# Five chunks instead of six prepared up front, with a third chunk on the late path and the start-up and schedule order of all engines retuned

A Trainium2 kernel in raw Bass, reviewed for correctness before it was run.

## The reference

~~~python
import numpy as np
import jax
import jax.numpy as jnp
def _softmax(x, axis=-1):
    return jax.nn.softmax(x, axis=axis)
def _gelu(x):
    return jax.nn.gelu(x, approximate=True)
def _silu(x):
    return jax.nn.silu(x)
def _sigmoid(x):
    return jax.nn.sigmoid(x)
def _layernorm(x, axis=-1, eps=1e-05):
    m = jnp.mean(x, axis=axis, keepdims=True)
    v = jnp.var(x, axis=axis, keepdims=True)
    return (x - m) / jnp.sqrt(v + eps)
def _scatter_add(tgt, idx, src, axis=0):
    return tgt.at[idx].add(src)
def _segment_sum(src, seg, n):
    return jax.ops.segment_sum(src, seg, n)
kernel_name = 'mk_adj_preln_d1_adj_r2_1dba7e'
def setup_inputs(seed: int=0):
    np.random.seed(seed)
    _w = jnp.asarray
    def _rec_inputs():
        import jax
        import jax.numpy as jnp
        _gk = jax.random.key(seed)
        x = -0.0002928 + 1 * jax.random.normal(jax.random.fold_in(_gk, 1), (4096, 256), jnp.float32)
        _a = jax.random.bernoulli(jax.random.fold_in(_gk, 2), 0.000488281, (4096, 4096))
        _a = jnp.logical_or(_a, jnp.swapaxes(_a, -1, -2))
        _a = jnp.logical_or(_a, jnp.eye(4096, dtype=bool))
        _af = _a.astype(jnp.float32)
        _af = _af * jax.random.uniform(jax.random.fold_in(_gk, 3), (4096, 4096), jnp.float32, 0.05, 1)
        adj = _af
        return (x, adj)
    x, adj = _rec_inputs()
    def _L0_gnn_setup():
        import jax, jax.numpy as jnp
        import numpy as np
        N = 4096
        DIN = 256
        DOUT = 256
        key = jax.random.key(seed)
        k1, k2, k3 = jax.random.split(key, 3)
        x = jax.random.normal(k1, (N, DIN), dtype=jnp.float32)
        adj = jax.random.uniform(k2, (N, N), dtype=jnp.float32)
        W = jax.random.normal(k3, (DIN, DOUT), dtype=jnp.float32) * (1.0 / np.sqrt(DIN))
        b = jnp.zeros((DOUT,), dtype=jnp.float32)
        return {'x': x, 'adj': adj, 'W': W, 'b': b}
    _L0_gnn_all = _L0_gnn_setup()
    _L0_gnn_in = {k: v for k, v in _L0_gnn_all.items() if k in ('W', 'b')}
    del _L0_gnn_all
    return {'x': x, 'adj': adj, 'L0_gnn_W': _L0_gnn_in['W'], 'L0_gnn_b': _L0_gnn_in['b']}
def reference(x, adj, L0_gnn_W, L0_gnn_b):
    import jax
    import jax.numpy as jnp
    def _L0_gnn_ref(x, adj, W, b):
        import jax, jax.numpy as jnp
        import numpy as np
        N = 4096
        DIN = 256
        DOUT = 256
        rowsum = adj.sum(axis=1)
        d_inv_sqrt = jnp.where(rowsum > 0, rowsum ** (-0.5), 0.0)
        normalized_adj = d_inv_sqrt[:, None] * adj * d_inv_sqrt[None, :]
        support = normalized_adj @ x
        out = support @ W + b
        return jax.nn.relu(out)
    h = jnp.maximum(_layernorm(x, axis=-1), 0.0)
    x = x + _L0_gnn_ref(h, adj, L0_gnn_W, L0_gnn_b)
    return x
_drawn_inputs = setup_inputs
def setup_inputs(seed=0):
    import zlib
    import numpy as np
    out = dict(_drawn_inputs(seed))
    spreads = {'L0_gnn_b': (0.0, 0.1)}
    factors = {}
    for name, (base, spread) in spreads.items():
        noise = np.random.default_rng([zlib.crc32(name.encode()), seed]).standard_normal(out[name].shape)
        drawn = base * np.exp(spread * noise) if base else spread * noise
        out[name] = jnp.asarray(drawn.astype(out[name].dtype))
    for name, factor in factors.items():
        out[name] = (out[name] * factor).astype(out[name].dtype)
    return out
~~~

## The kernel before

This version passed the check below.

Parts that the change does not touch are left out, as marked.

~~~python
from contextlib import ExitStack
import numpy as np
import concourse.bass as bass
from concourse import mybir
ALU = mybir.AluOpType
ACT = mybir.ActivationFunctionType
F32 = mybir.dt.float32
F32R = mybir.dt.float32r
P = 128
DMA = 16
EPS = 1e-5
TINY = float(np.finfo(np.float32).tiny)
PW = 512
BW = PW // P
SLOT = 4
WIDTHS = [2] * 14 + [4]
NP = 8
NB = 32
STEPS = len(WIDTHS)
LAST = STEPS - 1
FIRST = [sum(WIDTHS[:k]) for k in range(STEPS)]
NARROW = [w == 2 for w in WIDTHS]
RAW = 7
NC = NB // BW
AHEAD = 6
MADE_IN = {6: 7, 7: 9}
LOADING = {k - 4: c for c, k in MADE_IN.items()}
MEASURING = {k - 3: c for c, k in MADE_IN.items()}
SAVING = {k - 2: c for c, k in MADE_IN.items()}
SPREADING = {k - 1: c for c, k in MADE_IN.items()}
SHIFTING = {k: c for c, k in MADE_IN.items()}
PROJECTING = {k + 1: c for c, k in MADE_IN.items()}
EARLY = 4
HELD = 2
QUICK = 6
FIRST_PART = 4
WARM = 16
FILL = 4
OWN = 3
OFF_BY_GPSIMD = (3, 4, 5)
AT_ONCE = {0: 1, 1: 2}
def panel_order(k):
    return list(range(HELD, NP)) + list(range(HELD)) if k in (0, LAST) else list(range(NP))
def slot_table():
    table = []
    for k, width in enumerate(WIDTHS):
        n = SLOT // width
        order = panel_order(k)
        for q in range(NP // n):
            table.append((k, q, order[q * n:(q + 1) * n]))
    return table
SLOTS = slot_table()
BASE = [next(g for g, slot in enumerate(SLOTS) if slot[0] == k) for k in range(STEPS)]
def nat_table():
    table, m = [], EARLY
    for g in range(len(SLOTS)):
        end = min(EARLY + min(2 * (g + 1), g + 4) + max(0, g - 20) // 6, 2 * NB)
        table.append(range(m, end))
        m = end
    return table
NATS = nat_table()
def summed_in(j):
    return next((g for g in range(len(SLOTS)) if 2 * j + 1 in NATS[g]), 0)
def scale_slots():
    table = {}
    for g, (k, q, _) in enumerate(SLOTS):
        for m in NATS[g]:
            if m % 2 and m // 2 >= RAW * BW:
                last = BASE[LAST] - 1
                table.setdefault(min(g + 2, last), []).append(m // 2)
    return table
MADE = scale_slots()
def slot_done(g):
    k, q, panels = SLOTS[g]
    return NP * k + (q + 1) * len(panels) if g >= 0 else 0
def pieces(g):
    return sum(2 if NARROW[k] else 1 for k, _, _ in SLOTS[:g + 1]) if g >= 0 else 0
def at_least(eng, sem, value):
    if value > 0:
        eng.wait_ge(sem, value)
def build(nc, x, x_late, x_t, adj, adj_t, w, b, means_dram, d_dram, out):
    N, D = adj.shape[0], w.shape[2]
    FD = D // P
    HALF = N // 2
    LN = 4
    LA = 4
    RING = 3
    ROT = 2
    LX = 4
    adj_rows = adj.rearrange("(p j) (c k) -> j c p k", p=P, k=HALF)
    with ExitStack() as ctx:
        def sb(name, shape, dt=F32):
            return ctx.enter_context(nc.sbuf_tensor(name, shape, dt))
        def ps(name, shape):
            return ctx.enter_context(nc.psum_tensor(name, shape, F32))
        def sem(name):
            return ctx.enter_context(nc.semaphore(name))
# ... lines 98 to 104 left out
        minus_half = sb("minus_half", [P, BW])
        stats = sb("stats", [P, NB, 6])
        moments = sb("moments", [P, OWN * BW, 2])
        mean2 = sb("mean2", [P, BW])
        mean_dif = sb("mean_dif", [P, BW])
# ... lines 110 to 112 left out
        var = sb("var", [P, BW])
        minus_mean = sb("minus_mean", [P, NB])
        rstd = sb("rstd", [P, NB])
        part = sb("part", [P, NB, 2])
        row_sum = sb("row_sum", [P, NB])
        row_safe = sb("row_safe", [P, NB])
        row_pos = sb("row_pos", [P, NB])
        row_pow = sb("row_pow", [P, NB])
        d = sb("d", [P, NB])
        s = sb("s", [P, NB])
        G = sb("G", [P, NB, 2, D], F32R)
        acc = sb("acc", [P, NP - HELD, FD, PW])
# ... lines 125 to 138 left out
        def h(c):
            flat = acc[:, c, :, :].rearrange("p f r -> p (f r)") if c < AHEAD else turned[c % 2][:, :]
            return flat.rearrange("p (t f) -> p t f", f=D)
        def d_row(i):
# ... lines 143 to 202 left out
        def use(key, pair, signal, count):
            uses[key] = (pair, over[pair])
            over[pair] = (signal, count)
        for c in range(AHEAD):
            if c in AT_ONCE:
                for pair in range(ROT):
                    use(("turn", c, pair), pair, hT_ready, c + 1)
            elif c < FIRST_PART:
                use(("turn", c), c % ROT, hT_ready, c + 1)
            else:
                use(("turn", c), c % ROT, hT_parts_ready, parts_count(c))
        gathered = 0
        for k in range(STEPS):
            for pos, i in enumerate(panel_order(k)):
                if pos == 0 and k in PROJECTING:
                    c = PROJECTING[k]
                    signal, count = (raw_ready, c + 1) if c < RAW else (hW_ready, c - RAW + 1)
                    use(("project", c), gathered % ROT, signal, count)
                if i >= HELD:
# ... lines 222 to 229 left out
        def chunk_product(c):
            return held[c % HELD] if c < AHEAD else pair_of(("project", c))
        def G_count(j):
            return j - RAW * BW + 1
# ... lines 234 to 237 left out
        def _(sp):
            def load_x(c):
                if c >= AHEAD:
                    sp.wait_ge(hW_done, min(c - 1, AHEAD))
                    at_least(sp, hT_parts_ready, parts_count(c - 2))
                sp.dma_start(h(c), x[c]).then_inc(x_landed[c], DMA)
            def save_mean(c):
                sp.wait_ge(mean_ready, c - OWN + 1)
                sp.dma_start(means_dram[c - AHEAD], minus_mean[:, c * BW:(c + 1) * BW]).then_inc(mean_saved, DMA)
                sp.dma_start(hT(c), x_late[c - AHEAD]).then_inc(x_late_landed, DMA)
            def spread_mean(c):
                n = c - AHEAD
                sp.wait_ge(mean_saved, DMA * (n + 1))
                at_least(sp, shifted, FD * n)
                row = means_dram[n].rearrange("p t -> (p t)").rearrange("(o r) -> o r", o=1)
                sp.dma_start(mean_row[:, :], row.to_broadcast([P, PW])).then_inc(mean_row_landed, DMA)
            def save_d():
                sp.wait_ge(s_ready, NB)
                sp.dma_start(d_dram, d[:, :]).then_inc(d_saved, DMA)
            def spread_d():
                sp.wait_ge(d_saved, DMA)
                row = d_dram.rearrange("p j -> (p j)").rearrange("(o r) -> o r", o=1)
                for e in range(2):
                    half = row[:, e * HALF:(e + 1) * HALF]
                    sp.dma_start(nat[e][:, :], half.to_broadcast([P, HALF])).then_inc(d_row_landed[e], DMA)
            def load_nat(m):
                if m >= LN:
                    wait_summed(sp, m - LN)
                sp.dma_start(nat[m % LN][:, :], adj_rows[m // 2, m % 2]).then_inc(nat_landed[m % LN], DMA)
            def load_slot(g):
                at_least(sp, lo_ready, pieces(g - LA))
                sp.dma_start(at[g % LA][:, :, :], adj_t[g]).then_inc(at_landed[g % LA], DMA)
            half = BW // 2
            sp.dma_start(h(0)[:, 0:half, :], x[0][:, 0:half, :]).then_inc(x_first, DMA)
            sp.dma_start(w_sb[:, :, :], w).then_inc(w_landed, DMA)
            sp.dma_start(h(0)[:, half:BW, :], x[0][:, half:BW, :]).then_inc(x_landed[0], DMA)
            load_x(1)
            for c in range(2, AHEAD):
                load_x(c)
                load_nat(c - 2)
            load_slot(0)
            load_slot(1)
            sp.dma_start(b_sb[:, :], b).then_inc(b_landed, DMA)
            order = panel_order(LAST)
            for g, (k, q, _) in enumerate(SLOTS):
                if k == LAST and q == 1:
                    wait_summed(sp, 2 * NB - 1)
                    sp.wait_ge(G_ready, G_count(NB - 1))
                    for pos in range(LX):
                        sp.dma_start(x_out(pos), x_t[order[pos]]).then_inc(x_out_landed[pos], DMA)
                if g == BASE[LAST]:
                    spread_d()
                if q == 0 and k in LOADING:
                    load_x(LOADING[k])
                if q == 1 and k in SAVING:
                    save_mean(SAVING[k])
                if q == 1 and k in SPREADING:
                    spread_mean(SPREADING[k])
                for m in NATS[g]:
                    load_nat(m)
                if g == 0:
                    load_slot(2)
                if g + 3 < len(SLOTS):
                    load_slot(g + 3)
                if g == BASE[LAST] - 1:
# ... lines 303 to 313 left out
            for e in range(LX):
                pieces_stored = len(range(e, NP, LX)) + (FD - 1 if e == (NP - 1) % LX else 0)
                sp.wait_ge(stored[e], DMA * pieces_stored)
        @block.scalar
        def _(act):
            def sum_nat(m):
                act.wait_ge(nat_landed[m % LN], DMA * (m // LN + 1))
                nc.scalar.activation(nat[m % LN][:, :], nat[m % LN][:, :], ACT.Copy,
                                     accum_out=part[:, m // 2, m % 2:m % 2 + 1]).then_inc(nat_summed, 1)
            def round_tile(g, c):
                j = FIRST[SLOTS[g][0]] + c
                if c == 0:
# ... lines 326 to 328 left out
                nc.scalar.activation(hi[g % RING][:, 2 * c:2 * c + 2, :], at[g % LA][:, 2 * c:2 * c + 2, :],
                                     ACT.Copy, scale=s[:, j:j + 1]).then_inc(hi_ready, 1)
            def round_slot(g):
                if NARROW[SLOTS[g][0]]:
                    for c in range(2):
                        round_tile(g, c)
                    return
                act.wait_ge(at_landed[g % LA], DMA * (g // LA + 1))
                at_least(act, panel_done, slot_done(g - RING))
                nc.scalar.copy(hi[g % RING][:, :, :], at[g % LA][:, :, :]).then_inc(hi_ready, 1)
            def take_turned(c):
                act.wait_ge(h_turned, c + 1)
                at_least(act, hW_done, c - 1)
                pair = pair_of(("turn", c))
                if c in OFF_BY_GPSIMD:
                    nc.scalar.activation(hT(c), pair[:, :, :], ACT.Relu).then_inc(hT_ready, 1)
                else:
                    nc.scalar.copy(hT(c), pair[:, :, :]).then_inc(hT_ready, 1)
            def take_part(c, t):
                last = t + AT_ONCE[c] == BW
                if last:
                    act.wait_ge(h_turned, c + 1)
                else:
                    act.wait_ge(part_turned, part_before(c, t))
                columns = slice(t * P, (t + AT_ONCE[c]) * P)
                nc.scalar.copy(hT(c)[:, :, columns], pair_of_part(c, t)[:, :, columns]
                               ).then_inc(hT_ready if last else part_hT_ready, 1)
            def round_w():
                act.wait_ge(w_landed, DMA)
                nc.scalar.copy(w_hi[:, :, :], w_sb[:, :, :]).then_inc(w_hi_made, 1)
            def take_high(c):
                act.wait_ge(h_turned, c + 1)
                nc.scalar.activation(hT_part(c, 0), pair_of(("turn", c))[:, :, :], ACT.Relu).then_inc(hT_hi_made, 1)
            def rectify_h(c):
                act.wait_ge(shifted, FD * (c - AHEAD + 1))
                nc.scalar.activation(hT_part(c, 0), hT(c), ACT.Relu).then_inc(hT_hi_made, 1)
            def round_raw(c):
                act.wait_ge(hW_done, c + 1)
                nc.scalar.copy(G[:, BW * c:BW * (c + 1), 0, :],
                               chunk_product(c)[:, :, :].rearrange("p a (t f) -> p (a t) f", f=D)
                               ).then_inc(raw_hi_made, 1)
            def take_product(c):
                act.wait_ge(hW_done, c + 1)
                nc.scalar.copy(hW(c), chunk_product(c)[:, :, :].rearrange("p a (t f) -> p (a t) f", f=D)
                               ).then_inc(hW_ready, 1)
            def rectify(pos):
                act.wait_ge(scaled, pos + 1)
                for f in range(FD):
                    nc.scalar.activation(total(pos)[:, f, :], total(pos)[:, f, :], ACT.Relu,
                                         bias=b_sb[:, f:f + 1]).then_inc(rectified, 1)
            def add_b(pos):
                act.wait_ge(x_out_landed[pos % LX], DMA * (pos // LX + 1))
                for f in range(FD):
                    nc.scalar.activation(x_out(pos)[:, f, :], x_out(pos)[:, f, :], ACT.Identity,
                                         bias=b_sb[:, f:f + 1]).then_inc(b_added, 1)
            for t in range(BW):
                take_part(0, t)
            take_part(1, 0)
            take_part(1, 2)
            round_w()
            for c in range(AHEAD - 2):
                round_raw(c)
                if c < 2:
                    sum_nat(c)
                if c + 2 < FIRST_PART:
                    take_turned(c + 2)
                else:
                    take_high(c + 2)
                if c >= 2:
                    sum_nat(c)
            round_tile(0, 0)
            round_raw(AHEAD - 2)
            round_tile(0, 1)
            round_slot(1)
            round_raw(AHEAD - 1)
            for g, (k, q, _) in enumerate(SLOTS):
                if g + 2 < len(SLOTS):
                    round_slot(g + 2)
                if q == 0 and k in PROJECTING:
                    if PROJECTING[k] < RAW:
                        round_raw(PROJECTING[k])
                    else:
                        take_product(PROJECTING[k])
                if q == 1 and k in SHIFTING:
                    rectify_h(SHIFTING[k])
                for m in NATS[g]:
                    sum_nat(m)
                if k == LAST:
                    if q == 0:
                        act.wait_ge(b_landed, DMA)
                    elif q - 1 < QUICK:
                        rectify(q - 1)
                    if q >= QUICK:
                        add_b(q)
        @block.gpsimd
        def _(pool):
            step = [0]
            def then(ins):
# ... lines 427 to 433 left out
            def means_of(c):
# ... lines 435 to 438 left out
                nc.gpsimd.tensor_scalar(minus_mean[:, tiles], mean2[:, :], -0.5, None,
                                        ALU.mult).then_inc(mean_ready, 1)
                pool.wait_ge(mean_ready, c - OWN + 1)
            def rstd_of(c):
                tiles = slice(c * BW, (c + 1) * BW)
                if c < OWN:
                    pool.wait_ge(moments_made, tiles.stop)
                    then(nc.gpsimd.tensor_scalar(var[:, :], moments[:, tiles, 1], EPS, None, ALU.add))
# ... lines 447 to 449 left out
                then(nc.gpsimd.tensor_tensor(out=mean_dif[:, :], in0=stats[:, tiles, 1], in1=stats[:, tiles, 4],
                                             op=ALU.subtract))
                then(nc.gpsimd.tensor_tensor(out=m2[:, :], in0=stats[:, tiles, 2], in1=stats[:, tiles, 5],
                                             op=ALU.add))
# ... lines 454 to 459 left out
                                        op=ALU.pow).then_inc(rstd_ready, 1)
            def scale_of(j):
                one = slice(j, j + 1)
                wait_summed(pool, 2 * j + 1)
                then(nc.gpsimd.tensor_tensor(out=row_sum[:, one], in0=part[:, j, 0:1], in1=part[:, j, 1:2],
                                             op=ALU.add))
                nc.gpsimd.tensor_scalar(row_pos[:, one], row_sum[:, one], 0.0, None, ALU.is_gt)
                then(nc.gpsimd.tensor_scalar(row_safe[:, one], row_sum[:, one], TINY, None, ALU.max))
                then(nc.gpsimd.tensor_tensor(out=row_pow[:, one], in0=row_safe[:, one], in1=minus_half[:, 0:1],
                                             op=ALU.pow))
                then(nc.gpsimd.tensor_tensor(out=d[:, one], in0=row_pow[:, one], in1=row_pos[:, one], op=ALU.mult))
                pool.wait_ge(rstd_ready, j // BW + 1)
                nc.gpsimd.tensor_tensor(out=s[:, one], in0=d[:, one], in1=rstd[:, one],
                                        op=ALU.mult).then_inc(s_ready, 1)
            def take_means_off(c):
                tiles = slice(c * BW, (c + 1) * BW)
                means = minus_mean[:, tiles].rearrange("p (t o) -> p t o", o=1).to_broadcast([P, BW, D])
                nc.gpsimd.tensor_tensor(out=h(c), in0=h(c), in1=means, op=ALU.add).then_inc(h_ready, BW)
            rstd_of(0)
            for c in OFF_BY_GPSIMD:
                means_of(c)
                take_means_off(c)
            scale_of(0)
            rstd_of(1)
            scale_of(1)
            for j in range(2, NB):
                k = SLOTS[summed_in(j) - 1][0]
                if k in MEASURING and SLOTS[summed_in(j - 1) - 1][0] < k:
                    means_of(MEASURING[k])
                    rstd_of(MEASURING[k])
                scale_of(j)
                if j < AHEAD:
                    rstd_of(j)
            pool.wait_ge(b_landed, DMA)
            nc.gpsimd.tensor_scalar(minus_b[:, :], b_sb[:, :], -1.0, None, ALU.mult).then_inc(minus_b_made, 1)
        @block.vector
        def _(dve):
            def take_stats(c, tiles=range(BW)):
                for t in tiles:
                    if c == 0 and t == 0:
                        dve.wait_ge(x_first, DMA)
                    if t == (BW // 2 if c == 0 else 0):
                        dve.wait_ge(x_landed[c], DMA)
                    nc.vector.bn_stats(stats[:, c * BW + t, :], h(c)[:, t, :]).then_inc(stats_made, 1)
            def measure_and_centre(c, tiles):
                take_stats(c, tiles)
                for t in tiles:
                    j = BW * c + t
                    dve.wait_ge(stats_made, j + 1)
                    nc.vector.bn_aggr(moments[:, j, :], stats[:, j, :]).then_inc(moments_made, 1)
                for t in tiles:
                    j = BW * c + t
                    dve.wait_ge(moments_made, j + 1)
                    nc.vector.tensor_scalar(h(c)[:, t, :], h(c)[:, t, :], moments[:, j, 0:1], 0.0,
                                            ALU.subtract, ALU.max).then_inc(h_ready, 1)
            def rest_of_raw(c):
                dve.wait_ge(raw_hi_made, c + 1)
                tiles = slice(BW * c, BW * (c + 1))
                nc.vector.tensor_tensor(out=G[:, tiles, 1, :],
                                        in0=chunk_product(c)[:, :, :].rearrange("p a (t f) -> p (a t) f", f=D),
                                        in1=G[:, tiles, 0, :].bitcast(F32), op=ALU.subtract).then_inc(raw_ready, 1)
            def rest_of_w():
                dve.wait_ge(w_hi_made, 1)
                nc.vector.tensor_tensor(out=w_lo[:, :, :], in0=w_sb[:, :, :], in1=w_hi[:, :, :].bitcast(F32),
                                        op=ALU.subtract).then_inc(w_parts_ready, 1)
            def rest_of_turned(c):
                dve.wait_ge(hT_hi_made, parts_count(c))
                nc.vector.scalar_tensor_tensor(out=hT_part(c, 1), in0=pair_of(("turn", c))[:, :, :], scalar=0.0,
                                               in1=hT_part(c, 0).bitcast(F32), op0=ALU.max,
                                               op1=ALU.subtract).then_inc(hT_parts_ready, 1)
            def shift(c):
                n = c - AHEAD
                dve.wait_ge(x_late_landed, DMA * (n + 1))
                dve.wait_ge(mean_row_landed, DMA * (n + 1))
# ... lines 534 to 537 left out
            def rest_of_h(c):
                dve.wait_ge(hT_hi_made, parts_count(c))
                nc.vector.scalar_tensor_tensor(out=hT_part(c, 1), in0=hT(c), scalar=0.0,
                                               in1=hT_part(c, 0).bitcast(F32), op0=ALU.max,
                                               op1=ALU.subtract).then_inc(hT_parts_ready, 1)
            def make_G(j):
                c = j // BW
# ... lines 545 to 549 left out
                nc.vector.scalar_tensor_tensor(out=G[:, j, 1, :], in0=own, scalar=s[:, j:j + 1],
                                               in1=G[:, j, 0, :].bitcast(F32), op0=ALU.mult,
                                               op1=ALU.subtract).then_inc(G_ready, 1)
            def subtract(g, c=0):
                k = SLOTS[g][0]
                dve.wait_ge(hi_ready, pieces(g - 1) + c + 1)
                at_least(dve, panel_done, slot_done(g - RING))
                if NARROW[k]:
                    j = FIRST[k] + c
                    tiles = slice(2 * c, 2 * c + 2)
                    nc.vector.scalar_tensor_tensor(out=lo[g % RING][:, tiles, :], in0=at[g % LA][:, tiles, :],
                                                   scalar=s[:, j:j + 1], in1=hi[g % RING][:, tiles, :].bitcast(F32),
                                                   op0=ALU.mult, op1=ALU.subtract).then_inc(lo_ready, 1)
                else:
                    nc.vector.tensor_tensor(out=lo[g % RING][:, :, :], in0=at[g % LA][:, :, :],
                                            in1=hi[g % RING][:, :, :].bitcast(F32),
                                            op=ALU.subtract).then_inc(lo_ready, 1)
            def gather(k, pos):
                i = panel_order(k)[pos]
# ... lines 569 to 573 left out
                if k == 0:
                    nc.vector.tensor_copy(own, pair[:, :, :]).then_inc(taken, 1)
                else:
                    dve.wait_ge(taken, (NP - HELD) * (k - 1) + i - HELD + 1)
                    nc.vector.tensor_tensor(out=own, in0=pair[:, :, :], in1=own, op=ALU.add).then_inc(taken, 1)
            def scale_rows(pos):
                i = panel_order(LAST)[pos]
                dve.wait_ge(d_row_landed[i * PW // HALF], DMA)
                if i < HELD:
                    dve.wait_ge(out_ready, pos - (NP - HELD) + 1)
                    if pos < NP - 1:
                        dve.wait_ge(panel_done, NP * LAST + pos + 1)
                else:
                    dve.wait_ge(taken, (NP - HELD) * LAST + i - HELD + 1)
                if pos < NP - 1:
                    whole = held[i] if i < HELD else total(pos)
                    row = d_row(i).rearrange("q (o r) -> q o r", o=1).to_broadcast([P, FD, PW])
                    nc.vector.tensor_tensor(out=total(pos), in0=whole[:, :, :], in1=row,
# ... lines 592 to 601 left out
                                        op=ALU.add).then_inc(out_ready, 1)
            def finish(pos, f):
                if pos == QUICK and f == 0:
                    dve.wait_ge(minus_b_made, 1)
                dve.wait_ge(scaled, pos + 1 + (f if pos == NP - 1 else 0))
                dve.wait_ge(b_added, FD * (pos - QUICK) + f + 1)
                last = nc.vector.scalar_tensor_tensor(out=x_out(pos)[:, f, :], in0=total(pos)[:, f, :],
                                                      scalar=minus_b[:, f:f + 1], in1=x_out(pos)[:, f, :],
                                                      op0=ALU.max, op1=ALU.add)
                if f == FD - 1 or pos == NP - 1:
                    last.then_inc(out_ready, 1)
            nc.vector.memset(mean_row[:, 0:P], 0.0).then_inc(zeros_made, 1)
            first, second = range(BW // 2), range(BW // 2, BW)
            for t in first:
                measure_and_centre(0, range(t, t + 1))
            measure_and_centre(0, second)
            for c in range(1, OWN):
                measure_and_centre(c, first)
                measure_and_centre(c, second)
            for c in range(OWN, AHEAD):
                take_stats(c)
                if c == AHEAD - 1:
                    rest_of_w()
                rest_of_raw(c - 3)
            rest_of_turned(AHEAD - 2)
            rest_of_raw(AHEAD - 3)
            rest_of_turned(AHEAD - 1)
            subtract(0, 0)
            rest_of_raw(AHEAD - 2)
            subtract(0, 1)
            subtract(1, 0)
            piece = 3
            for g, (k, q, panels) in enumerate(SLOTS):
                if NARROW[k] and NARROW[SLOTS[g + 2][0]]:
                    for p in range(2):
                        gather(k, 2 * q + p)
                        if (g, p) == (2, 1):
                            rest_of_raw(AHEAD - 1)
                        upto = 2 * g + p + (4 if g < 3 else 5)
                        for n in range(piece, upto):
                            subtract(n // 2, n % 2)
                        piece = upto
                elif NARROW[k]:
                    for p in range(2):
                        gather(k, 2 * q + p)
                    subtract(g + 2)
                elif g + 2 < len(SLOTS):
                    subtract(g + 2)
                if q == 0 and k in PROJECTING and PROJECTING[k] < RAW:
                    rest_of_raw(PROJECTING[k])
                if q == 0 and k in MEASURING:
                    take_stats(MEASURING[k])
                if q == 0 and k in SHIFTING:
                    shift(SHIFTING[k])
                if q == 2 and k in SHIFTING:
                    rest_of_h(SHIFTING[k])
                for j in MADE.get(g, ()):
                    make_G(j)
                if k == LAST:
                    if 1 <= q <= QUICK:
                        add_x(q - 1)
                    gather(k, q)
                    scale_rows(q)
                    for f in range(FD):
                        if q == NP - 1:
                            scale_last(f)
# ... lines 668 to 670 left out
        def _(pe):
# ... lines 672 to 675 left out
            def turn_tile(c, t, into):
# ... lines 677 to 680 left out
                return mm
            def turn(c):
                pair_free(("turn", c))
                for t in range(BW):
                    mm = turn_tile(c, t, pair_of(("turn", c)))
                mm.then_inc(h_turned, 1)
            def turn_part(c, t):
                if c == 1 and t > 0:
                    pe.wait_ge(hT_ready, 1)
                else:
                    at_least(pe, part_hT_ready, part_before(c, t) - (2 if c == 0 else 1))
                for tile in range(t, t + AT_ONCE[c]):
                    mm = turn_tile(c, tile, pair_of_part(c, t))
                mm.then_inc(h_turned if t + AT_ONCE[c] == BW else part_turned, 1)
            def project(c, tiles=range(BW)):
                half = BW // 2
                if tiles[0] == 0:
                    at_least(pe, raw_ready, c - 1)
                for tile in tiles:
# ... lines 700 to 702 left out
                    elif tile % AT_ONCE[c] == 0:
                        if tile + AT_ONCE[c] == BW:
                            pe.wait_ge(hT_ready, c + 1)
                        else:
                            pe.wait_ge(part_hT_ready, part_before(c, tile))
                    own = chunk_product(c)[:, tile // half, tile % half * D:(tile % half + 1) * D]
                    for f in range(FD):
                        mm = nc.tensor.matmul(own, hT(c)[:, f, tile * P:(tile + 1) * P], w_sb[:, f, :],
                                              start=(f == 0), stop=(f == FD - 1))
                if tiles[-1] == BW - 1:
                    mm.then_inc(hW_done, 1)
            def project_parts(c):
                if c < AHEAD:
                    at_least(pe, raw_ready, c - 1)
                else:
                    pair_free(("project", c))
                pe.wait_ge(w_parts_ready, 1)
                pe.wait_ge(hT_parts_ready, parts_count(c))
                half = BW // 2
                for tile in range(BW):
                    own = chunk_product(c)[:, tile // half, tile % half * D:(tile % half + 1) * D]
                    rows = slice(tile * P, (tile + 1) * P)
                    for f in range(FD):
# ... lines 726 to 730 left out
            def multiply(k, pos, i, g, p, only=None):
                if only is not None and only > 0:
                    into = pair_of(("panel", k, i))
                elif i < HELD:
                    into = held[i]
                    if k == 0:
                        pe.wait_ge(raw_ready, AHEAD - (AHEAD - 1 - i) % HELD)
                else:
                    into = pair_of(("panel", k, i))
                    pair_free(("panel", k, i))
                n = len(SLOTS[g][2])
                outer = [(c, f) for f in range(FD) for c in range(WIDTHS[k])] if (k, pos) == (LAST, NP - 1) else \
                    [(c, f) for c in range(WIDTHS[k]) for f in range(FD) if only in (None, c)]
                for c, f in outer:
# ... lines 745 to 749 left out
                    if f == 0 and pos == 0:
                        if j < RAW * BW:
                            pe.wait_ge(raw_ready, j // BW + 1)
                        else:
                            pe.wait_ge(G_ready, G_count(j))
                    begins = c == 0 and (i >= HELD or k == 0)
# ... lines 756 to 762 left out
                    if (pos, c, f) == (0, 0, FD - 1) and k in PROJECTING:
                        project_parts(PROJECTING[k])
                if (k, pos) != (LAST, NP - 1) and only in (None, WIDTHS[k] - 1):
                    mm.then_inc(panel_done, 1)
            zeros = mean_row[:, 0:P]
            pe.wait_ge(zeros_made, 1)
            for _ in range(WARM):
                nc.tensor.matmul(moved[1][:, 0, 0:P], zeros, zeros, start=True, stop=True)
            pe.wait_ge(consts_made, 1)
            turn_part(0, 0)
            for _ in range(FILL):
                nc.tensor.matmul(moved[1][:, 0, 0:P], zeros, zeros, start=True, stop=True)
            turn_part(0, 1)
            pe.wait_ge(w_landed, DMA)
            project(0, range(1))
            turn_part(0, 2)
            project(0, range(1, 2))
            turn_part(0, 3)
            project(0, range(2, 3))
            turn_part(1, 0)
            project(0, range(3, 4))
            turn_part(1, 2)
            for c, n in ((1, 3), (2, 2), (3, 1)):
                if n:
                    project(c, range(n))
                turn(c + 1)
                project(c, range(n, BW))
            turn(5)
            project_parts(4)
            project_parts(5)
            for g, (k, q, panels) in enumerate(SLOTS):
                if g == 0:
                    for c in range(WIDTHS[k]):
                        for p, i in enumerate(panels):
                            multiply(k, p, i, g, p, c)
                    continue
                for p, i in enumerate(panels):
                    pos = q * len(panels) + p
                    multiply(k, pos, i, g, p)
def kernel(**inputs):
    import concourse.bacc as bacc
    from concourse.bass_utils import run_bass_kernel_spmd
    x, adj, w, b = (np.asarray(inputs[name]) for name in ("x", "adj", "L0_gnn_W", "L0_gnn_b"))
    n, dim = x.shape
    blocks = adj.reshape(NP, PW, P, NB)
    slots = [blocks[panels, :, :, FIRST[k]:FIRST[k] + WIDTHS[k]].transpose(2, 3, 0, 1).reshape(P, SLOT, PW)
             for k, _, panels in SLOTS]
    arrays = {
        "in_x": np.ascontiguousarray(x.reshape(P, NP, BW, dim).transpose(1, 0, 2, 3)),
        "in_x_late": np.ascontiguousarray(x.reshape(P, NP, BW, dim // P, P)[:, AHEAD:].transpose(1, 4, 3, 2, 0)
                                          .reshape(NP - AHEAD, P, dim // P, PW)),
        "in_x_t": np.ascontiguousarray(x.reshape(NP, PW, dim // P, P).transpose(0, 3, 2, 1)),
        "in_adj": np.ascontiguousarray(adj),
        "in_adj_t": np.ascontiguousarray(np.stack(slots)),
# ... lines 817 to 820 left out
    args = [nc.dram_tensor(name, a.shape, mybir.dt.from_np(a.dtype), kind="ExternalInput").ap()
            for name, a in arrays.items()]
    means_dram = nc.dram_tensor("means_dram", (NP - AHEAD, P, BW), F32).ap()
    d_dram = nc.dram_tensor("d_dram", (P, NB), F32).ap()
    out = nc.dram_tensor("out", arrays["in_x_t"].shape, F32, kind="ExternalOutput").ap()
# ... lines 826 to 829 left out
~~~

## The change

The change shortens the start of the kernel by preparing five row chunks of x before the main loop instead of six. Chunk 5 joins chunks 6 and 7 on the late path: its statistics are taken mid-loop, its transposed copy is loaded from DRAM, and its projection is slipped in between panel products. Work before the first panel is reordered so that both scaled slots 0 and 1 are rounded and subtracted early. The warm-up matmuls, the row-sum load table and the GpSimd scale order are retuned to match.

~~~diff
--- before.py
+++ after.py
@@ -21,10 +21,10 @@
 FIRST = [sum(WIDTHS[:k]) for k in range(STEPS)]
 NARROW = [w == 2 for w in WIDTHS]
 RAW = 7
 NC = NB // BW
-AHEAD = 6
-MADE_IN = {6: 7, 7: 9}
+AHEAD = 5
+MADE_IN = {5: 5, 6: 8, 7: 11}
 LOADING = {k - 4: c for c, k in MADE_IN.items()}
 MEASURING = {k - 3: c for c, k in MADE_IN.items()}
 SAVING = {k - 2: c for c, k in MADE_IN.items()}
 SPREADING = {k - 1: c for c, k in MADE_IN.items()}
@@ -33,12 +33,12 @@
 EARLY = 4
 HELD = 2
 QUICK = 6
 FIRST_PART = 4
-WARM = 16
-FILL = 4
+WARM = 8
+FILL = 1
 OWN = 3
-OFF_BY_GPSIMD = (3, 4, 5)
+OFF_BY_GPSIMD = (3, 4)
 AT_ONCE = {0: 1, 1: 2}
 def panel_order(k):
     return list(range(HELD, NP)) + list(range(HELD)) if k in (0, LAST) else list(range(NP))
 def slot_table():
@@ -53,9 +53,10 @@
 BASE = [next(g for g, slot in enumerate(SLOTS) if slot[0] == k) for k in range(STEPS)]
 def nat_table():
     table, m = [], EARLY
     for g in range(len(SLOTS)):
-        end = min(EARLY + min(2 * (g + 1), g + 4) + max(0, g - 20) // 6, 2 * NB)
+        lead = 3 if g < 4 else 4
+        end = min(EARLY + min(2 * (g + 1), g + lead) + max(0, g - 20) // 6, 2 * NB)
         table.append(range(m, end))
         m = end
     return table
 NATS = nat_table()
@@ -268,14 +269,15 @@
                 at_least(sp, lo_ready, pieces(g - LA))
                 sp.dma_start(at[g % LA][:, :, :], adj_t[g]).then_inc(at_landed[g % LA], DMA)
             half = BW // 2
             sp.dma_start(h(0)[:, 0:half, :], x[0][:, 0:half, :]).then_inc(x_first, DMA)
+            sp.dma_start(h(0)[:, half:BW, :], x[0][:, half:BW, :]).then_inc(x_landed[0], DMA)
             sp.dma_start(w_sb[:, :, :], w).then_inc(w_landed, DMA)
-            sp.dma_start(h(0)[:, half:BW, :], x[0][:, half:BW, :]).then_inc(x_landed[0], DMA)
             load_x(1)
             for c in range(2, AHEAD):
                 load_x(c)
                 load_nat(c - 2)
+            load_nat(EARLY - 1)
             load_slot(0)
             load_slot(1)
             sp.dma_start(b_sb[:, :], b).then_inc(b_landed, DMA)
             order = panel_order(LAST)
@@ -386,21 +388,22 @@
             take_part(1, 0)
             take_part(1, 2)
             round_w()
             for c in range(AHEAD - 2):
+                if c == 2:
+                    sum_nat(2)
                 round_raw(c)
                 if c < 2:
                     sum_nat(c)
                 if c + 2 < FIRST_PART:
                     take_turned(c + 2)
                 else:
                     take_high(c + 2)
-                if c >= 2:
-                    sum_nat(c)
-            round_tile(0, 0)
+                if c == 2:
+                    sum_nat(3)
+            round_slot(0)
+            round_slot(1)
             round_raw(AHEAD - 2)
-            round_tile(0, 1)
-            round_slot(1)
             round_raw(AHEAD - 1)
             for g, (k, q, _) in enumerate(SLOTS):
                 if g + 2 < len(SLOTS):
                     round_slot(g + 2)
@@ -480,17 +483,18 @@
                 means_of(c)
                 take_means_off(c)
             scale_of(0)
             rstd_of(1)
+            rstd_of(2)
             scale_of(1)
             for j in range(2, NB):
                 k = SLOTS[summed_in(j) - 1][0]
                 if k in MEASURING and SLOTS[summed_in(j - 1) - 1][0] < k:
                     means_of(MEASURING[k])
                     rstd_of(MEASURING[k])
                 scale_of(j)
-                if j < AHEAD:
-                    rstd_of(j)
+                if OWN <= j - 2 < AHEAD:
+                    rstd_of(j - 2)
             pool.wait_ge(b_landed, DMA)
             nc.gpsimd.tensor_scalar(minus_b[:, :], b_sb[:, :], -1.0, None, ALU.mult).then_inc(minus_b_made, 1)
         @block.vector
         def _(dve):
@@ -622,26 +626,24 @@
                 take_stats(c)
                 if c == AHEAD - 1:
                     rest_of_w()
                 rest_of_raw(c - 3)
-            rest_of_turned(AHEAD - 2)
             rest_of_raw(AHEAD - 3)
             rest_of_turned(AHEAD - 1)
-            subtract(0, 0)
+            for n in range(4):
+                subtract(n // 2, n % 2)
             rest_of_raw(AHEAD - 2)
-            subtract(0, 1)
-            subtract(1, 0)
-            piece = 3
+            piece = 4
             for g, (k, q, panels) in enumerate(SLOTS):
                 if NARROW[k] and NARROW[SLOTS[g + 2][0]]:
                     for p in range(2):
                         gather(k, 2 * q + p)
-                        if (g, p) == (2, 1):
+                        if (g, p) == (2, 0):
                             rest_of_raw(AHEAD - 1)
-                        upto = 2 * g + p + (4 if g < 3 else 5)
-                        for n in range(piece, upto):
+                            continue
+                        for n in range(piece, 2 * g + p + 5):
                             subtract(n // 2, n % 2)
-                        piece = upto
+                        piece = 2 * g + p + 5
                 elif NARROW[k]:
                     for p in range(2):
                         gather(k, 2 * q + p)
                     subtract(g + 2)
@@ -786,11 +788,9 @@
                 if n:
                     project(c, range(n))
                 turn(c + 1)
                 project(c, range(n, BW))
-            turn(5)
             project_parts(4)
-            project_parts(5)
             for g, (k, q, panels) in enumerate(SLOTS):
                 if g == 0:
                     for c in range(WIDTHS[k]):
                         for p, i in enumerate(panels):
~~~

## The check

The check is the build for the chip, then a run in the instruction-level simulator with its race detector on. The run must end, and the outputs must be finite and agree with the reference within bounds. The ways it can end:

A. it passes
B. a data race: two accesses to the same memory (SBUF, PSUM or DRAM) that nothing orders, a PSUM bank conflict among them
C. a semaphore race: a wait that different increments can meet, or an increment or clear that is not ordered with a wait and can change what the wait sees
D. deadlock or hang: instructions wait on each other for ever, whether the build finds the cycle, the simulator stops, or the run times out
E. NaN or inf turns up in an output or on the way
F. wrong values: finite, but they differ from the reference by more than the check allows
G. a read of memory that was never written or still holds another tile's data, or an access out of bounds
H. the build refuses the kernel: no space, an operand or instruction that the hardware rules do not allow, or a check of the builder such as low-precision accumulation
I. the chip stops the program with an error

## The review, before the run

**Derived tables.** With `MADE_IN = {5: 5, 6: 8, 7: 11}` the late steps are:
- LOADING 1, 4, 7
- MEASURING 2, 5, 8
- SAVING 3, 6, 9
- SPREADING 4, 7, 10
- SHIFTING 5, 8, 11
- PROJECTING 6, 9, 12

Chunk 5 feeds tiles 20–23 (steps 10 and 11), chunk 6 feeds steps 12 and 13, and chunk 7 feeds step 14. Every projection comes early enough.

**GpSimd order.** `scale_of(j)` waits `rstd_ready >= j // BW + 1` on its own engine, so a late `rstd_of` would hang. Chunks 0–2 come first, chunks 3 and 4 at j=5 and 6. Under the new `NATS`, the measuring test fires once each at j=8, 14 and 21. These precede j=20, 24 and 28, so there is no hang. The stats they need come from DVE at slots 8, 20 and 32, and DVE gets there using only scales already made.

**Row sums.** `NATS` ends run 6, 8, 9, 10, 12, 13 and so on, finishing at slot 51. ACT rounds slot 4k at iteration 4k-2 and needs sum 4k+3. That sum is made at iteration 4k-3 or earlier (k=1: iteration 1; k=2: iteration 4). `load_nat(EARLY - 1)` supplies the fourth early load. ACT sums 0, 1, 2, 3 in order.

**raw_ready.** DVE calls `rest_of_raw` for 0, 1, 2, 3, then 4 at `(g, p) == (2, 0)`, then 5 and 6 in steps 6 and 9, so counts match chunk numbers. PE's `AHEAD - (AHEAD - 1 - i) % HELD` gives 5 for held[0] (chunk 4) and 4 for held[1] (chunk 3). Both are reached before slot 3 needs them.

**Subtract pieces.** Pieces 0–3 are done up front, then 4, 5, 6, 7. None follows (2,0), and 8 and 9 follow (2,1). After that there is one per panel, ending at 112 = pieces(55). Nothing is skipped or repeated.

**PSUM pairs.** Pair 0 last holds turn 4 (`hT_parts_ready` 1) and pair 1 holds turn 3 (`hT_ready` 4). The first panels wait on those. Project 5 takes pair 0, and the next user of that pair waits on `raw_ready` 6.

**turned[].**
- `load_x(5)` waits `hW_done` 4, so project(3) has read turned[1].
- `load_x(6)` waits `hW_done` 5.
- `load_x(7)` waits `hW_done` min(6,5)=5 and `hT_parts_ready` 2. Since `rest_of_h(5)` follows `rectify_h(5)`, both readers of turned[1] are done.

**Shared late semaphores.** SP issues x_late(6) at slot 25. By then `load_slot(27)` has waited for pieces(23), which DVE produces after `shift(5)`, so the earlier x_late has landed. Slot 37 is ordered the same way. `mean_row` is guarded by `shifted`.

**Start-up cycle.** PE's project_parts(4) needs `rest_of_raw(2)` and `rest_of_turned(4)`, both ahead of the four subtracts. `round_slot(0)` needs `scale_of(1)`, whose sums 2 and 3 are already in ACT's stream. No cycle found.

**Chunk 7.** `make_G(28)` falls at slot 48, the slot in which chunk 7 is projected. PE needs nothing later than DVE slot 47, ACT takes the product after `round_slot(50)`, and DVE then proceeds. It is tight but not circular.

**Shapes.** `x_late` and `means_dram` both scale with `NP - AHEAD` = 3.

**Least trusted place.** `rstd_of(1)` is now followed directly by `rstd_of(2)`. The final pow of the first appears to read the single `var` buffer. The first instruction of the second overwrites `var` after waiting only on `moments_made`. Earlier, `scale_of` calls with their `then` waits stood between such pairs.

This is a write after a read on one in-order engine. The Trainium skill's GPSIMD reference says each core works through its own 16 partitions instruction by instruction, so the values are safe. A detector that demands a semaphore even here would report a race. The visible code proves that same-engine reads after writes get waits.

The unseen `hT_part` placement is the second doubt. The `min(c - 1, AHEAD)` wait suggests the helpers were written for more late chunks.

A 0.61, B 0.25, C 0.03, D 0.05, E 0.01, F 0.02, G 0.01, H 0.02, I 0.00

Forecast: A

## The result

The version failed with a data race.

~~~text
RaceCondition: Single-core race (core 0)
WRITE(var) without proper synchronization with prior op READ(var) which is Pool instruction #24, but this WRITE is only synchronized with Pool instructions through #23.
Prior Instruction I-970 :  PL TensorTensor wait:S[pool_step]>=10 out=[dt.float32@rstd_set+4:[[32, 128], [1, 4]]] in=[dt.float32@var_set:[[4, 128], [1, 4]], dt.float32@minus_half_set:[[4, 128], [1, 4]]] op=AluOpType.pow  update:S[rstd_ready]++1
Current Instruction I-972 :  PL TensorScalarPtr wait:S[moments_made]>=12 out=[dt.float32@var_set:[[4, 128], [1, 4]]] in=[dt.float32@moments_set+17:[[24, 128], [2, 4]], 0.00001] op0=AluOpType.add reverse0=False op1=AluOpType.bypass reverse1=False apply_transpose=False is_tensor_scalar_addr=False is_scalar_tensor_tensor=False is_tensor_tensor_scan=False negate_second_output=False  update:S[pool_step]++1
~~~

## The repair

A later version passed the same check. Against the failing version:

~~~diff
--- before.py
+++ after.py
@@ -438,18 +438,19 @@
                 tiles = slice(c * BW, (c + 1) * BW)
                 pool.wait_ge(stats_made, tiles.stop)
                 then(nc.gpsimd.tensor_tensor(out=mean2[:, :], in0=stats[:, tiles, 1], in1=stats[:, tiles, 4],
                                              op=ALU.add))
                 nc.gpsimd.tensor_scalar(minus_mean[:, tiles], mean2[:, :], -0.5, None,
                                         ALU.mult).then_inc(mean_ready, 1)
                 pool.wait_ge(mean_ready, c - OWN + 1)
             def rstd_of(c):
                 tiles = slice(c * BW, (c + 1) * BW)
+                at_least(pool, rstd_ready, c)
                 if c < OWN:
                     pool.wait_ge(moments_made, tiles.stop)
                     then(nc.gpsimd.tensor_scalar(var[:, :], moments[:, tiles, 1], EPS, None, ALU.add))
                     nc.gpsimd.tensor_tensor(out=rstd[:, tiles], in0=var[:, :], in1=minus_half[:, :],
                                             op=ALU.pow).then_inc(rstd_ready, 1)
                     return
                 then(nc.gpsimd.tensor_tensor(out=mean_dif[:, :], in0=stats[:, tiles, 1], in1=stats[:, tiles, 4],
                                              op=ALU.subtract))
                 then(nc.gpsimd.tensor_tensor(out=m2[:, :], in0=stats[:, tiles, 2], in1=stats[:, tiles, 5],
~~~

## Why

**The lines.** The change moves the call `rstd_of(2)` forward in the GpSimd stream, from behind `scale_of(2)`, so it now reads `scale_of(0)`, `rstd_of(1)`, `rstd_of(2)`, `scale_of(1)`.

For `c < OWN`, `rstd_of` is two instructions on one scratch buffer. The first writes `var[:, :]` from `moments` after `pool.wait_ge(moments_made, tiles.stop)`. The second is the `pow` that reads `var[:, :]`, writes `rstd[:, tiles]` and ends in `.then_inc(rstd_ready, 1)`. The function then returns without waiting for that increment.

**How the message comes about.**
- The prior instruction is a `pow` writing `rstd_set+4`, which is tile 4, so it belongs to `rstd_of(1)`. It waits `S[pool_step]>=10` and updates `S[rstd_ready]`.
- The current instruction writes `var_set` and waits `S[moments_made]>=12`. With `BW` = 4, `tiles.stop` is 12 for `c` = 2, so it is the first instruction of `rstd_of(2)`.
- `moments_made` is raised by the Vector engine's `bn_aggr`. Nothing on that side waits for the `pow`, so this wait carries no news of it.
- The latest Pool completion known at that point is #23. That fits the producer of `var`, on which the `pow` itself waited; the `pow` is #24. The write of `var` after the read of `var` is therefore unordered.

**Why the earlier version passed.** There, a `scale_of` stood between every two calls of `rstd_of`.
- Between `rstd_of(0)` and `rstd_of(1)`, `scale_of(0)` waits `rstd_ready` for 0 // 4 + 1 = 1, which is the first `pow`.
- Between `rstd_of(1)` and `rstd_of(2)` came `scale_of(1)` and `scale_of(2)`. Their `rstd_ready` waits ask only for 1 and would not cover the second `pow`. Their `then` steps wait on later Pool instructions. The message counts synchronisation "through" an instruction number, so such a wait also covers the earlier `pow`. This reading is inferred, because the body of `then` is not printed.

The ordering was thus a by-product of call order, and the new adjacency removed it. The other calls keep their separation. Chunks 3 and 4 run at `j` = 5 and 6, each after a `scale_of`, and the measured chunks also have `scale_of` calls between them.

**The repair.** It is one line at the head of `rstd_of`: `at_least(pool, rstd_ready, c)`. The calls come in the order of `c` and each gives one increment, so exactly `c` increments precede call `c`. For `c` = 0 no wait is emitted. For `c` = 2 the wait asks for 2, and the second increment is the `pow` of `rstd_of(1)`.

The overwrite now waits on completion of the last reader. That is a real ordering, not a way round the detector. It cannot deadlock, since the awaited increments come from earlier instructions of the same queue. Placed before the `c < OWN` branch, it also stands ahead of the writes to the other scratch buffers that `rstd_of` uses on the late path. The diff holds nothing else, and the repaired version passed, so the rest of the retuned schedule needed no correction to pass this check.

**Not settled.** The stop shows an ordering that was missing, not a wrong number. No run compares the values of the failing version with the reference. Moving `rstd_of(2)` back behind `scale_of(1)` should also restore the order (not run).

## On a chip

Harm on a chip is doubtful, and no chip run is shown. The Trainium skill's page "GPSIMD Engine Reference" says each core starts the next Pool instruction when it has finished its own share of the current one, and its stated hazard is reading partitions that a different core wrote. Here both instructions keep each partition on the same core, so `var` is probably read before it is overwritten, though that page gives no measurement of a write after a read.

## The review in hindsight

The review found the exact place. It named `rstd_of(1)` followed by `rstd_of(2)`, the single `var`, the wait on `moments_made` alone, and the `scale_of` calls that used to stand between. It still forecast A, with B at 0.25.

The step that went wrong is resting the forecast on "This is a write after a read on one in-order engine", followed by "so the values are safe". That answers whether the numbers come out right. The check runs a race detector, and letter B asks whether anything orders the two accesses. The review said that a detector demanding a semaphore "would report a race", and then took it as more likely that this one does not, without a line of code to support it.

The code held a hint. `means_of` also has one scratch buffer, `mean2`, and waits after its last reader with `pool.wait_ge(mean_ready, c - OWN + 1)`, so a following `means_of` finds `mean2` free. That wait also serves the reader of `minus_mean`, so it is not proof. On its printed late path `rstd_of` ends in `.then_inc(rstd_ready, 1)` with no such wait; the early branch, left out before the review, ends the same way in the repair's diff. No awaited Pool increment could be pointed to between the `pow` and the overwrite, so the suspicion was never closed.

The second doubt, the placement of `hT_part`, came to nothing: the repaired version passed without touching it.

## What to carry to other kernels

When calls on one engine are reordered, list each helper's single scratch buffers and ask which awaited increment follows the last read before the next call overwrites it. An ordering supplied only by whatever used to run between two calls disappears when they become neighbours. The detector in this run demanded a semaphore for a write after a read on the same GpSimd queue, so an argument from program order does not close the question. Placing the wait on the previous call's completion inside the helper makes it independent of what runs between two calls, as the repair does; the repair's count `c` still relies on the calls coming in the order of `c`.
